# A change to a kernel

A Trainium2 kernel in raw Bass. Each change is traced through the code before it is run; then its result is given, and at the end why.

## The inputs

From the reference program:

~~~python
kernel_name = 'mk_conv_preact_d4_conv_nchw64_r2_9d4c15'
~~~

The reference program's inputs, by name, type and shape:

~~~text
x: float32 [2, 32, 64, 64]
L0_conv_conv_w: float32 [32, 32, 3, 3]
L0_conv_off_w: float32 [18, 32, 3, 3]
L0_conv_off_b: float32 [18]
L0_conv_mask_w: float32 [9, 32, 3, 3]
L0_conv_mask_b: float32 [9]
L0_conv_gamma: float32 [32]
L0_conv_beta: float32 [32]
L1_conv_weight: float32 [32, 32, 1, 1]
L1_conv_alpha_x: float32 []
L1_conv_alpha_w: float32 []
L2_conv_offset_w: float32 [18, 32, 3, 3]
L2_conv_offset_b: float32 [18]
L2_conv_deform_w: float32 [32, 32, 3, 3]
L2_conv_deform_b: float32 [32]
L3_conv_w1: float32 [32, 32]
L3_conv_b1: float32 [32]
L3_conv_w2: float32 [32, 32]
L3_conv_b2: float32 [32]
L3_conv_w3: float32 [32, 32]
L3_conv_b3: float32 [32]
~~~

## The kernel

This version passes the check below. Parts that the changes do not touch are left out, as marked.

~~~python
import concourse.bass as bass
from concourse import mybir
from contextlib import ExitStack
F32 = mybir.dt.float32
BF16 = mybir.dt.bfloat16
I32 = mybir.dt.int32
U32 = mybir.dt.uint32
ALU = mybir.AluOpType
ACT = mybir.ActivationFunctionType
AXIS_X = mybir.AxisListType.X
B, C, H, W = 2, 32, 64, 64
N = H * W
TAPS = 9
P = 128
TILES = N // P
# ... lines 16 to 19 left out
BLK = 512
NBLK = N // BLK
CORNERS = 4
# ... lines 23 to 29 left out
DEFORMS = 2
SLOTS = 4
# ... lines 32 to 35 left out
BAND_PAIRS = BANDS // 2
ROW_SETS = BAND_ROWS // 4
# ... lines 38 to 41 left out
TILE_AT = {1 + 5 * i // 4: i for i in range(GATHERED[0])}
PAIRS = TILES // 2
KEY_QUADS = TILES // 4
FIRST_MERGED = 4
MERGED = (PAIRS - FIRST_MERGED) // 2
MAXIMA = 32
SCORED = [4, 5, 5, 5, 5, 4, 4, 0]
MERGED_SCORED = [3, 7, 3, 7, 3, 6, 3, 0]
LAST_SCORED = [0, 0, 6, 7, 7, 7, 5, 0]
NONE_SCORED = [0] * 8
FIRST_FILLS = 16
FILLS_BESIDE = [[0, 1, 2], [3, 4, 5], [6, 7, 8], [9, 10], [11, 12], [13, 14], [15], []]
SCORED_BESIDE = [0, 0, 0, 4, 8, 8, 12, 0]
FILLS = FIRST_FILLS + NBLK - 2
SCORES, SUMS, FREE, SAMPLES = 0, 4, 5, 7
def build(nc, x, off_w, off_b, conv_w, gamma, beta, l1_w, l1_ax, l1_aw, off2_w, off2_b, conv2_w, conv2_b,
          w123, b123, out):
    ctx = ExitStack()
    with ctx:
        def sb(name, shape, dt=F32):
            return ctx.enter_context(nc.sbuf_tensor(name, shape, dt))
        def sem(name):
            return ctx.enter_context(nc.semaphore(name))
        quad_table = [[nc.dram_tensor(f"quad_table_{d}_{b}", [QPIX, CORNERS * C], F32, kind="Internal").ap()
                       for b in range(B)] for d in range(DEFORMS)]
        pos_dram = [[nc.dram_tensor(f"positions_{b}_{h}", [P, BLK], F32, kind="Internal").ap() for h in range(2)]
                    for b in range(B)]
        band_dram = [nc.dram_tensor(f"bands_{k}", [P, BLK], F32, kind="Internal").ap() for k in range(3)]
        xs = sb("x_state", [B * C, N])
        x_of = [xs[C * b:C * b + C, :] for b in range(B)]
# ... lines 72 to 74 left out
        at = 2 * TAPS * CHUNK
        far_corners = y_all[:, at:at + 2 * TAPS * CORNERS * C].rearrange("p (b n) -> p b n", b=B)
        at += 2 * TAPS * CORNERS * C
# ... lines 78 to 89 left out
        work = sb("probs_and_weighted", [P, 4 * BLK + CORNERS * TAPS * C])
        keys = [work[:, KEY_QUADS * P * b:KEY_QUADS * P * (b + 1)] for b in range(B)]
        weighted = work[:, 4 * BLK:4 * BLK + CORNERS * TAPS * C]
        tile_data = sb("tile_data", [P, SLOTS * TAPS * CORNERS * C + B * TILES * TAPS * CORNERS])
        gathered = tile_data[:, 0:SLOTS * TAPS * CORNERS * C].rearrange("p (u n) -> p u n", u=SLOTS)
        corner_w = tile_data[:, SLOTS * TAPS * CORNERS * C:].rearrange("p (t k) -> p t k", t=B * TILES)
# ... lines 96 to 100 left out
        band_cols = sb("band_columns", [P, BAND_PAIRS + ROW_SETS])
# ... lines 102 to 104 left out
        row_w = tile_data[:, SLOTS * TAPS * CORNERS * C:]
# ... lines 106 to 111 left out
        minus_x = sb("minus_x", [P, 1])
# ... lines 113 to 122 left out
        conv_w_sb = [sb(f"conv_w_{d}", [3 * C, 3, C]) for d in range(DEFORMS)]
        col = sb("columns", [B * C, 3])
# ... lines 125 to 141 left out
        psum = ctx.enter_context(nc.psum_tensor("psum", [P, 8, BLK], F32))
# ... lines 143 to 163 left out
        band_x, band_id = ([y_all[:, (2 * u + k) * chunk:(2 * u + k + 1) * chunk].rearrange("p (t n) -> p t n", t=3)
# ... lines 165 to 186 left out
        convs_turned = sem("convs_turned"); offs_ready = sem("offs_ready"); indexed = sem("indexed")
        rows_turned = sem("rows_turned"); rows_copied = sem("rows_copied")
# ... lines 189 to 202 left out
        far_stored = sem("far_stored"); far_gathers = [sem(f"far_gathers_{b}") for b in range(B)]
        reach_ready = sem("reach_ready"); reach_turned = sem("reach_turned"); reach_known = sem("reach_known")
        affine_ready = sem("affine_ready"); conv_stat = sem("conv_stats_done")
        conv_rep_loaded = sem("conv_rep_loaded"); stack_made = sem("stack_made"); band_steps = sem("band_steps")
        bands_made = sem("bands_made"); bands_dumped = sem("bands_dumped"); bands_turned = sem("bands_turned")
        bands_cleared = sem("bands_cleared")
        bands_copied = sem("bands_copied"); bands_loaded = [sem(f"bands_loaded_{u}") for u in range(2)]
        first_bands = sem("first_bands_loaded")
        band_dist_x = sem("band_dist_x"); band_hat_x = sem("band_hat_x"); band_dist_y = sem("band_dist_y")
        band_hat_y = sem("band_hat_y"); selected = sem("bands_selected"); band_rows = sem("band_rows_done")
        band_prods = sem("band_products"); band_convs = sem("band_convs"); parts_copied = sem("conv_parts_copied")
        parts_added = sem("conv_parts_added"); dense_read = sem("dense_read")
        gathers = [sem(f"gathers_{u}") for u in range(SLOTS)]
        tile_steps = sem("tile_steps"); samples = sem("samples_ready"); turned = sem("samples_turned")
        vals_ready = sem("vals_ready"); outs = sem("outs_done"); outs_read = sem("outs_read")
        bn_out = sem("bn_out")
        l1_g = sem("l1_g"); l1_signs = sem("l1_signs"); l1_tanh = sem("l1_tanh"); l1_mm = sem("l1_mm")
        block_stat = sem("block_stats"); relu_added = sem("relu_added"); l1_added = sem("l1_added"); finished_stat = sem("finished_stats")
        l1w_tanh = sem("l1w_tanh"); l1w_ready = sem("l1w_ready")
        g3_ready = sem("g3_ready"); filled = sem("bank_filled"); high_taken = sem("high_taken"); fill_read = sem("fill_read")
        weights_spread = sem("weights_spread"); rest_cols = sem("rest_columns"); q_ready = sem("q_ready")
        chunk_scored = sem("chunk_scored"); maxed = sem("maxed"); nm_steps = sem("nm_steps")
        nm_ready = sem("nm_ready"); nm_mm = sem("nm_mm"); nm_rows = sem("nm_rows")
        scored = sem("scores_ready"); probs_ready = sem("probs_ready"); summed = sem("sums_done")
        sums_copied = sem("sums_copied"); sum_steps = sem("sum_steps"); residuals = sem("residuals_added")
        x_final = sem("x_final")
        block = ctx.enter_context(nc.Block())
        SHIFTS = [(sy, sx, [(dy, dx) for dy in range(2) for dx in range(2)
                            if (dy == 1 or sy == 0) and (dx == 1 or sx == 0)]) for sy in range(2) for sx in range(2)]
        N_CONST = 16 * (9 * DEFORMS + 11)
        NM_STEPS, SUM_STEPS = 5, 6
        def lin(n, scale=1, off=0):
            var, step, start = n
            if isinstance(var, int):
                return (var * step + start) * scale + off
            return var * (step * scale) + (start * scale + off)
# ... lines 239 to 243 left out
        IMAGE = [slice(C * b, C * b + C) for b in range(B)]
        def pair_of(i):
            return (i, 1, 0)
        def slot_of(b, pair, u):
            var, step, start = pair
# ... lines 249 to 253 left out
        def tile_no(b, pair, u):
            var, step, start = pair
            return (var, 2 * step, 2 * start + FIRST_OF[b] + u)
# ... lines 257 to 262 left out
        def fill_bank(b, n):
            if isinstance(n, tuple):
                return SAMPLES if b else FREE + 1
            return SAMPLES if b else SCORES + n % 4
        def beside_tile(t):
            c = sum(SCORED_BESIDE[:t])
            return FILLS_BESIDE[t], range(c, c + SCORED_BESIDE[t])
        FILL_AT = [(NBLK - 2, d) for d in range(1, KEY_QUADS)] + [(NBLK - 1, d) for d in range(KEY_QUADS)]
        PARTS_BANK, ADDED_BANK, TURNED_BANK = 3, 4, 4
        def mix_bank(b, ky):
            return 3 * b + ky
        TURN_BANK = (6, 7)
        OUT_BANK = 6
        ROW_BANK = 4
        def rows_at(value, size=1):
            return slice(value, value + size) if isinstance(value, int) else bass.ds(value, size)
        def merged_pair(j, t):
            var, step, start = j
            return (var, 2 * step, 2 * start + FIRST_MERGED + t // 2), t % 2
        QUADS_READY = (5, 4)
        def quad_write(op, q, d, b, on_scalar=False, y0=0, y1=H):
            dy, dx = q // 2, q % 2
            dst = quads[C * q:C * q + C, b, 0:GRID * PITCH].rearrange("p (y x) -> p y x", x=PITCH)
            dst = dst[:, 1 - dy + y0:1 - dy + y1, 1 - dx:1 - dx + W]
            src = x_of[b].rearrange("p (y x) -> p y x", x=W)[:, y0:y1, :]
            n = NORM_2 if d else NORM_0
            scale, bias = norm[IMAGE[b], n, 0:1], norm[IMAGE[b], n, 1:2]
            if on_scalar:
                return op(dst, src, ACT.Identity, scale=scale, bias=bias)
            return op(dst, src, scale, bias, ALU.mult, ALU.add)
        def taken(b, fills):
            var, stp, start = fills
            if not isinstance(var, int):
                return (var, stp, start - 6 * (b + 1))
# ... lines 297 to 311 left out
        def _(sp):
            for h in range(2):
                for b in range(B):
                    here = slice(N // 2 * h, N // 2 * (h + 1))
                    sp.dma_start(x_of[b][:, here], x[b].rearrange("c h w -> c (h w)")[:, here]).then_inc(x_loaded[h], 16)
# ... lines 317 to 325 left out
            for d, w in enumerate((conv_w, conv2_w)):
                sp.dma_start(conv_w_sb[d][:, :, :], w.rearrange("g p o -> p g o")).then_inc(consts_loaded, 16)
            for j, v in enumerate((gamma, beta)):
                sp.dma_start(col[0:C, j:j + 1], v).then_inc(consts_loaded, 16)
            for b in range(B):
                sp.dma_start(col[IMAGE[b], 2:3], conv2_b).then_inc(consts_loaded, 16)
# ... lines 332 to 357 left out
            def store_rows(b):
                for g0, g1 in ((0, 3), (3, 6), (6, 9)):
                    t0, t1 = 4 * g0, min(4 * g1, QTILES)
                    sp.wait_ge(rows_copied, 9 * b + g1)
# ... lines 362 to 368 left out
            sp.wait_ge(indexed, 1)
            sp.wait_ge(rows_turned, 9)
            sp.wait_ge(bands_turned, BAND_PAIRS)
            for m in range(STEPS // 3):
                if m == 1:
                    store_rows(1)
                    sp.wait_ge(indexed, B)
                    sp.wait_ge(rows_turned, 9 * B)
                if m >= 2:
                    sp.wait_ge(selected, 3 * (m - 1))
                    sp.wait_ge(band_hat_y, 3 * (m - 1))
                for taps, loaded in (((0, 1), first_bands), ((1, 3), bands_loaded[0])) if m == 0 else (((0, 3), bands_loaded[m % 2]),):
                    row, held = C * (4 - DENSE + m // 3) + 6 * (m % 3) + 2 * taps[0], taps[1] - taps[0]
                    for k, dst, from_x in ((0, band_x, 1), (2, band_id, 0), (1, band_y, 0)):
                        src = bass.AP(band_dram[k].tensor, (row + from_x) * BLK, [[0, P], [2 * BLK, held], [1, BLK]])
                        sp.dma_start(dst[m % 2][:, taps[0]:taps[1], :], src).then_inc(loaded, 16)
            for b in range(B):
                sp.wait_ge(x_final, NBLK * (b + 1))
                sp.dma_start(out[b].rearrange("c h w -> c (h w)"), x_of[b]).then_inc(out_stored, 16)
            sp.wait_ge(out_stored, 16 * B)
        @block.gpsimd
        def _(pool):
# ... lines 391 to 434 left out
            for b in range(B):
                const(pool.iota(minus_x[W * b:W * b + W, :], [[0, 1]], base=-1, channel_multiplier=-1,
# ... lines 437 to 448 left out
            for j in range(BANDS):
                const(pool.memset(band_cols[W * (j % 2):W * (j % 2) + W, j // 2:j // 2 + 1], float(j)))
            for r in range(4):
                const(pool.iota(band_cols[C * r:C * r + C, BAND_PAIRS:], [[-4, ROW_SETS]], base=-r, channel_multiplier=0,
                                allow_small_or_imprecise_dtypes=True), consts_made)
            def gather(table, out, rows, done):
                for k in range(TAPS):
                    pool.indirect_dma_start(
                        out=out[:, k * CORNERS * C:(k + 1) * CORNERS * C], out_offset=None, in_=table,
                        in_offset=bass.IndirectOffsetOnAxis(ap=index_u[:, rows, k:k + 1], axis=0),
                    ).then_inc(done, 16)
            def far_table():
# ... lines 461 to 463 left out
                stored, part_of = 0, QPIX * CORNERS * C // P // 4
# ... lines 465 to 471 left out
                for b in range(B):
                    for q in range(CORNERS):
                        dy, dx = q // 2, q % 2
                        for y in range(0, H, 8):
                            at = ((y + 1 - dy) * PITCH + 1 - dx) * CORNERS * C + C * q
                            dst = bass.AP(quad_table[0][b].tensor, at,
                                          [[CORNERS * C, W], [PITCH * CORNERS * C, 8], [1, C]])
# ... lines 479 to 482 left out
            for d in range(DEFORMS):
# ... lines 484 to 501 left out
                for b in range(B):
                    pool.wait_ge(rows_stored[1][b], 48)
                    if b == 0:
                        pool.wait_ge(index_ready, 1)
                        for u in range(SLOTS):
                            gather(quad_table[1][b], gathered[:, u, :], u, gathers[u])
                    with pool.Fori(1 if b == 0 else 0, GATHERED[b] // SLOTS) as i:
                        for u in range(SLOTS):
                            await_samples((i, SLOTS, FIRST_OF[b] + u - SLOTS))
                            gather(quad_table[1][b], gathered[:, u, :], u, gathers[u])
        @block.vector
        def _(v):
# ... lines 514 to 558 left out
            def indices(b):
# ... lines 560 to 565 left out
                cw = corner_w[:, mine, :].rearrange("p t (k y x) -> p (t k) y x", k=TAPS, y=2)
# ... lines 567 to 571 left out
                v.scalar_tensor_tensor(index_f[:, mine, :], ff[:, :, :, 0], float(PITCH), ff[:, :, :, 1],
                                       ALU.mult, ALU.add).then_inc(indexed, 1)
                v.wait_ge(indexed, b + 1)
# ... lines 575 to 616 left out
            def weigh_rows(n, b, ky):
# ... lines 618 to 622 left out
                v.tensor_tensor(
                    out4, psum[:, mix_bank(b, ky), 0:TAP3].rearrange("p (k j c) -> p k j c", k=3, c=C),
                    corner_w[:, rows_at(at), 3 * ROWS4 * ky:3 * ROWS4 * (ky + 1)]
# ... lines 626 to 646 left out
            def far_setup():
# ... lines 648 to 656 left out
                for b in range(B):
# ... lines 658 to 672 left out
                    cw = corner_w[:, mine, :].rearrange("p t (k y x) -> p (t k) y x", k=TAPS, y=2)
# ... lines 674 to 682 left out
            def far_pair(n):
                for b in range(B):
                    v.wait_ge(far_gathers[b], lin(n, 16 * TAPS, 16 * TAPS))
                for b in range(B):
                    at = lin(n, 1, TILES * b + 1)
                    last = v.tensor_copy(index_u[:, b, :], index_f[:, rows_at(at), :].rearrange("p a k -> p (a k)"))
                last.then_inc(far_index, 1)
                for b in range(B):
# ... lines 691 to 693 left out
                    v.tensor_tensor(
                        MIXED[b].rearrange("p (q k c) -> p k q c", q=CORNERS, c=C),
                        far_corners[:, b, :].rearrange("p (k q c) -> p k q c", k=TAPS, q=CORNERS),
                        corner_w[:, rows_at(at), :].rearrange("p a (k q) -> p (a k) q", q=CORNERS)
                        [:, :, :, None].to_broadcast([P, TAPS, CORNERS, C]), ALU.mult).then_inc(weighed[b], 3)
# ... lines 699 to 701 left out
            def l0_group_stats(g):
                var, stp, start = g
                v.wait_ge(l0_outs_read, lin(g, 4, 4))
                v.bn_stats(conv_stats[:, :, :].rearrange("p j k -> p (j k)")[:, rows_at(lin(g, 6), 6)],
                           g2[:, rows_at(lin(g, BLK), BLK)]).then_inc(conv_stat, 1)
            def sample_l0():
# ... lines 708 to 710 left out
                        near_pair((0, 0, t))
                    with v.Fori(1, GROUPS) as g:
                        for t in range(4):
                            near_pair((g, 4, t))
                        l0_group_stats((g, 1, -1))
                with v.If(near == 0):
                    far_setup()
                    for t in range(4):
                        far_pair((0, 0, t))
                    with v.Fori(1, GROUPS) as g:
                        for t in range(4):
                            far_pair((g, 4, t))
                        l0_group_stats((g, 1, -1))
                l0_group_stats((0, 0, GROUPS - 1))
            def corner_products(n, cols, corners_of):
                wait(v, samples, lin(n))
                v.tensor_tensor(
                    weighted[:, :].rearrange("p (q k c) -> p k q c", q=CORNERS, c=C),
                    corners_of.rearrange("p (k q c) -> p k q c", k=TAPS, q=CORNERS),
                    corner_w[:, rows_at(cols), :].rearrange("p a (k q) -> p (a k) q", q=CORNERS)
                    [:, :, :, None].to_broadcast([P, TAPS, CORNERS, C]), ALU.mult).then_inc(tile_steps, 1)
            def corner_sums(n, u):
                v.wait_ge(tile_steps, lin(n, 2, 1))
                half = 2 * TAPS * C
                v.tensor_tensor(weighted[:, 0:half], weighted[:, 0:half], weighted[:, half:2 * half], ALU.add)\
                    .then_inc(tile_steps, 1)
                v.wait_ge(tile_steps, lin(n, 2, 2))
                wait(v, turned, lin(n, 1, -1))
                v.tensor_tensor(sampled[:, u, :], weighted[:, 0:half // 2], weighted[:, half // 2:half], ALU.add)\
                    .then_inc(samples, 1)
            def weight_corners(b, pair, u):
                var, stp, start = pair
                slot, turn = slot_of(b, pair, u)
                v.wait_ge(gathers[slot], lin(turn, 16 * TAPS, 16 * TAPS))
                own = lin((var, 2 * stp, 2 * start + FIRST_OF[b] + u))
                v.tensor_copy(index_u[:, slot, :], index_f[:, rows_at(own + SLOTS), :].rearrange("p a k -> p (a k)"))
                corner_products(tile_no(b, pair, u), own, gathered[:, slot, :])
            def sum_corners(b, pair, u):
                corner_sums(tile_no(b, pair, u), u)
            def finish(b, pair, u):
                v.wait_ge(outs, lin(tile_no(b, pair, u), 1, 1))
                var, stp, start = pair
                at = lin((var, 2 * stp, 2 * start + u), P)
                here = slice(at, at + P) if isinstance(at, int) else bass.ds(at, P)
                v.scalar_tensor_tensor(x_of[b][:, here], psum[IMAGE[b], SAMPLES, 3 * P:4 * P], col[IMAGE[b], 2:3], x_of[b][:, here],
                                       ALU.add, ALU.add).then_inc(outs_read, 1)
            def finished_block_stats(b, j):
                var, stp, start = j
                v.wait_ge(outs_read, lin((var, stp, start + FIRST_OF[b] // 4), 4, 4))
                kept = stats[IMAGE[b], :, :].rearrange("p j k -> p (j k)")
                v.bn_stats(kept[:, rows_at(lin(j, 6), 6)], x_of[b][:, rows_at(lin(j, BLK), BLK)])\
                    .then_inc(finished_stat, 1)
            def place_bands():
                at, over = [0], band_floor
                def band_step(ins):
                    at[0] += 1
                    ins.then_inc(band_steps, 1)
                    v.wait_ge(band_steps, at[0])
                v.wait_ge(convs_copied, 2)
# ... lines 770 to 778 left out
                band_step(v.tensor_tensor(band_no, over, band_no, ALU.is_gt))
                band_step(v.tensor_tensor(band_no, over, band_no, ALU.subtract))
                v.scalar_tensor_tensor(band_frac, band_no, -float(SPAN), band_pos, ALU.mult, ALU.add)\
                    .then_inc(bands_made, 1)
                for q in range(3):
                    mine = slice(C * q, C * q + C)
                    last = v.tensor_copy(stack[mine, :], ident[mine, mine])
                last.then_inc(stack_made, 1)
            def select_bands(n):
                v.wait_ge(band_hat_x, n + 1)
                v.wait_ge(*((bands_loaded[n // 3 % 2], 48 * (n // 6 + 1)) if n else (first_bands, 48)))
                if n >= 2:
                    v.wait_ge(band_rows, ROW_SETS * (n - 1))
                for j in range(BAND_PAIRS):
                    last = v.scalar_tensor_tensor(band_sel[:, n % 2, j, :], band_id[n // 3 % 2][:, n % 3, :],
                                                  band_cols[:, j:j + 1], band_x[n // 3 % 2][:, n % 3, :],
                                                  ALU.is_equal, ALU.mult)
                last.then_inc(selected, 1)
            def weigh_bands(n, m):
                v.wait_ge(band_rows, ROW_SETS * n + m + 1)
                v.wait_ge(band_hat_y, n + 1)
                if n:
                    v.wait_ge(band_convs, n)
                v.tensor_tensor(band_prod[:, m, :], psum[:, m, :], hat_y[n % 2][:, m, :], ALU.mult).then_inc(band_prods, 1)
            def finish_dense(i):
                v.wait_ge(parts_added, i + 1)
                j = NBLK - DENSE + i
                here = slice(BLK * j, BLK * j + BLK)
                v.scalar_tensor_tensor(x_of[0][:, here], psum[0:C, ADDED_BANK, :], col[0:C, 2:3], x_of[0][:, here],
                                       ALU.add, ALU.add).then_inc(dense_read, 1)
                v.wait_ge(dense_read, i + 1)
                kept = stats[IMAGE[0], :, :].rearrange("p j k -> p (j k)")
                v.bn_stats(kept[:, 6 * j:6 * j + 6], x_of[0][:, here]).then_inc(finished_stat, 1)
            def dense_and_tiles():
                select_bands(0)
                before = None
                for n in range(STEPS):
# ... lines 816 to 830 left out
                    if tile is not None:
                        weight_corners(0, pair_of(tile // 2), tile % 2)
                        sum_corners(0, pair_of(tile // 2), tile % 2)
                    if before is not None:
                        finish(0, pair_of(before // 2), before % 2)
# ... lines 836 to 841 left out
            def add_relu():
                for q in range(4):
                    here = slice(N // 4 * q, N // 4 * (q + 1))
                    v.wait_ge(bn_out, q + 1)
                    v.tensor_tensor(xs[:, here], xs[:, here], ys[:, here], ALU.add).then_inc(relu_added, 1)
# ... lines 847 to 852 left out
            def l1_normed():
# ... lines 854 to 856 left out
                for b in range(B):
                    for q in range(4):
                        last = v.tensor_scalar(l1_normed_q[C * q:C * q + C, b, :], x_of[b][:, N // 4 * q:N // 4 * (q + 1)],
                                               norm[IMAGE[b], NORM_1, 0:1], norm[IMAGE[b], NORM_1, 1:2],
# ... lines 861 to 866 left out
            def l1_add_out():
                done = []
                for h in range(2):
                    v.wait_ge(l1_mm, B + h + 1)
                    for q in range(4):
                        j = 2 * q + h
                        here = slice(BLK * j, BLK * j + BLK)
                        v.tensor_tensor(xs[:, here], xs[:, here], psum[0:B * C, j, :], ALU.add).then_inc(l1_added, 1)
# ... lines 875 to 880 left out
            def l3_variance():
                v.wait_ge(finished_stat, NBLK)
                v.bn_aggr(mv[IMAGE[0], NORM_3, 0:2], stats[IMAGE[0], 0:NBLK, :]).then_inc(var_ready, 1)
            def l3_normed():
                n, rows = NORM_3, IMAGE[0]
# ... lines 886 to 891 left out
                v.tensor_scalar(g2[0:C, :], x_of[0], norm[rows, n, 0:1], norm[rows, n, 1:2], ALU.mult, ALU.add)\
                    .then_inc(g3_ready, 1)
            def read_fill(b, n, block=None):
# ... lines 895 to 898 left out
                here = slice(lo, lo + BLK) if isinstance(lo, int) else bass.ds(lo, BLK)
                fills = n if isinstance(n, tuple) else (0, 0, n + FILLS * b)
                bank = psum[:, fill_bank(b, n), :]
                if kind in "qk":
# ... lines 903 to 905 left out
                    dst = (qa if kind == "q" else ka)[b][:, here]
# ... lines 907 to 918 left out
            def prepare_image_1(j, s):
                n, rows = NORM_3 + 1, IMAGE[1]
# ... lines 921 to 960 left out
            def sum_part(b, j, k):
                q = queries(b, j)
                total, inverse, quotient = att_sum[:, 0, :], att_sum[0:C, 1, :], att_sum[IMAGE[b], 2, :]
# ... lines 964 to 973 left out
                else:
                    v.wait_ge(sum_steps, lin(q, SUM_STEPS, 6))
                    at = lin(j, BLK)
                    here = slice(at, at + BLK) if isinstance(at, int) else bass.ds(at, BLK)
                    v.tensor_tensor(x_of[b][:, here], x_of[b][:, here], quotient, ALU.add).then_inc(x_final, 1)
            def take_queries(b, j):
# ... lines 980 to 983 left out
                here = slice(at, at + BLK) if isinstance(at, int) else bass.ds(at, BLK)
                v.tensor_copy(q_now, q_rep[b][:, here]).then_inc(q_ready, 1)
            def attend(b, j, first=False, last=False, tiles=False, prepare=None, ahead=False):
# ... lines 987 to 994 left out
                for s in range(KEY_QUADS):
                    if prepare is not None:
                        prepare(s)
                    if tiles and s % 2 == 0 and s:
                        finish(1, *merged_pair(j, s // 2 - 1))
# ... lines 1000 to 1011 left out
                    if tiles and s == KEY_QUADS - 1:
                        finish(1, *merged_pair(j, 3))
# ... lines 1014 to 1051 left out
            for b in range(B):
                last = v.tensor_copy(stats[0:C, NBLK * b:NBLK * b + NBLK, :], conv_stats[IMAGE[b], :, :])
            step(last)
            normalise(NORM_BN, IMAGE[0], stats[0:C, :, :], (col[0:C, 0:1], col[0:C, 1:2]))
            for b in range(B):
                last = v.tensor_copy(bn_affine[IMAGE[b], :], norm[0:C, NORM_BN, :])
# ... lines 1058 to 1073 left out
                corners(b)
                indices(b)
                if b == 0:
                    place_bands()
            dense_and_tiles()
            first = (0, 0, 0)
            for t in range(2 * FIRST_MERGED):
                if t == 0:
                    l3_variance()
                weight_corners(1, pair_of(t // 2), t % 2)
                sum_corners(1, pair_of(t // 2), t % 2)
                if t == 0:
                    l3_normed()
                else:
                    finish(1, pair_of((t - 1) // 2), (t - 1) % 2)
                    fills, chunks = beside_tile(t - 1)
                    for n in fills:
                        read_fill(0, n)
                    largest(0, first, chunks)
                if t == 4:
                    finished_block_stats(1, (0, 0, 0))
            take_queries(0, first)
            negated(0, first)
            finish(1, pair_of(FIRST_MERGED - 1), 1)
            finished_block_stats(1, (0, 0, 1))
            attention(0)
            attention(1)
        @block.scalar
        def _(act):
            act.preload_act_table(ACT.Sqrt)
            act.wait_ge(consts_made, 1)
            def deviation(n, rows):
                act.wait_ge(var_ready, n + 1)
                act.activation(mv[rows, n, 2:3], mv[rows, n, 1:2], ACT.Sqrt, bias=eps[rows, :]).then_inc(dev_ready, 1)
# ... lines 1108 to 1115 left out
            def copy_offsets(b):
                for h in range(2):
                    act.wait_ge(convs, 2 * b + h + 1)
                    act.activation(flat_0[:, b, h, :], psum[:, 2 * b + h, :], ACT.Identity).then_inc(convs_copied, 1)
                    if b == 1 and h == 0:
                        copy_bands()
            def copy_offsets_0(b, h):
                act.wait_ge(l0_convs, 2 * b + h + 1)
                act.activation(flat_0[:, b, h, :], psum[:, 2 * b + h, :], ACT.Identity).then_inc(l0_copied, 1)
# ... lines 1125 to 1128 left out
            def copy_image():
                act.wait_ge(img_turned, B)
                for m in range(2):
                    act.activation(img_t[:, 2 * C + BLK * m:2 * C + BLK * (m + 1)], psum[:, 4 + m, :], ACT.Identity)\
                        .then_inc(img_ready, 1)
            def hats_y(b):
                mine = slice(TILES * TAPS * b, TILES * TAPS * (b + 1))
                act.wait_ge(in_rows_ready, b + 1)
                act.activation(in_rows_off[:, mine], in_rows[:, mine], ACT.Abs, bias=row_shift[:, 4:5])\
                    .then_inc(off_rows_ready, 1)
                for j in range(ROWS4):
                    last = act.activation(row_dist[:, mine, j], in_rows[:, mine], ACT.Abs, bias=row_shift[:, j:j + 1])
# ... lines 1141 to 1145 left out
                act.activation(flat, flat, ACT.Relu, scale=-1.0, bias=ones[:, 0:1]).then_inc(hats_y_ready, 1)
            def distances_x(n):
# ... lines 1148 to 1151 left out
                act.activation(hat_x[:, u, :, :], pos_bc[:, m % 2, :, P * u:P * u + P], ACT.Abs, bias=minus_x[:, :])\
                    .then_inc(dist_x, 1)
            def hats_x(n):
                act.wait_ge(dist_x, n + 1)
                flat = hat_x[:, n % 2, :, :].rearrange("p k n -> p (k n)")
                act.activation(flat, flat, ACT.Relu, scale=-1.0, bias=ones[:, 0:1]).then_inc(hat_x_ready, 1)
            def take_vals(n, b):
                act.wait_ge(l0_sample_turned[b], n + 1)
                act.activation(vals[:, b, :], psum[0:3 * C, TURN_BANK[b], 0:TAP3], ACT.Identity).then_inc(l0_vals[b], 1)
            def take_outs(n):
                act.wait_ge(l0_outs, n + 1)
                act.activation(g2[:, P * n:P * n + P], psum[0:B * C, OUT_BANK, TAP3:TAP3 + P], ACT.Identity)\
                    .then_inc(l0_outs_read, 1)
            def sample_l0():
                act.preload_act_table(ACT.Abs)
                for n in range(TILES):
                    if n + 2 < TILES:
                        distances_x(n + 2)
                        hats_x(n + 2)
                    for b in range(B):
                        take_vals(n, b)
                    take_outs(n)
            def rows(b):
                if b:
                    act.wait_ge(rows_stored[1][b - 1], 48)
                for g in range(9):
                    act.wait_ge(rows_turned, 9 * b + g + 1)
                    m = min(4, QTILES - 4 * g)
                    act.activation(quad_rows[:, 4 * g:4 * g + m, :].rearrange("p t e -> p (t e)"),
                                   psum[:, ROW_BANK + (9 * b + g) % 4, 0:m * P], ACT.Identity).then_inc(rows_copied, 1)
            def tile(b, pair, u):
                n = tile_no(b, pair, u)
                act.wait_ge(turned, lin(n, 1, 1))
                act.activation(vals[:, u, :], psum[0:3 * C, SAMPLES, 0:3 * P], ACT.Identity)\
                    .then_inc(vals_ready, 1)
            def copy_bands():
                for j in range(BAND_PAIRS):
                    act.wait_ge(bands_turned, j + 1)
                    width = BAND_ROWS * C
                    halves = [(slice(0, P), width)] if j < BAND_PAIRS - 1 else \
                        [(slice(0, W), width), (slice(W, P), width - 2 * C)]
                    for part_of, width in halves:
                        last = act.activation(band_img[part_of, j, 0:width], psum[part_of, TURNED_BANK + j, 0:width],
                                              ACT.Identity)
                    last.then_inc(bands_copied, 1)
            def hats_of_bands(x, y):
                if x < STEPS:
                    act.wait_ge(*((bands_loaded[x // 3 % 2], 48 * (x // 6 + 1)) if x else (first_bands, 48)))
                    across = band_x[x // 3 % 2][:, x % 3, :]
                    act.activation(across, across, ACT.Abs, bias=minus_x[:, :]).then_inc(band_dist_x, 1)
                if 0 <= y < STEPS:
                    act.wait_ge(*((bands_loaded[y // 3 % 2], 48 * (y // 6 + 1)) if y else (first_bands, 48)))
                    if y >= 2:
                        act.wait_ge(band_prods, ROW_SETS * (y - 1))
                    for m in range(ROW_SETS):
                        last = act.activation(hat_y[y % 2][:, m, :], band_y[y // 3 % 2][:, y % 3, :], ACT.Abs,
                                              bias=band_cols[:, BAND_PAIRS + m:BAND_PAIRS + m + 1])
                    last.then_inc(band_dist_y, 1)
                if x < STEPS:
                    act.wait_ge(band_dist_x, x + 1)
                    act.activation(across, across, ACT.Relu, scale=-1.0, bias=ones[:, 0:1]).then_inc(band_hat_x, 1)
                if 0 <= y < STEPS:
                    act.wait_ge(band_dist_y, y + 1)
                    down = hat_y[y % 2].rearrange("p m n -> p (m n)")
                    act.activation(down, down, ACT.Relu, scale=-1.0, bias=ones[:, 0:1]).then_inc(band_hat_y, 1)
            def copy_parts(i):
                act.wait_ge(band_convs, TAPS * (i + 1))
                act.activation(conv_parts, psum[0:3 * C, PARTS_BANK, :], ACT.Identity).then_inc(parts_copied, 1)
            def dense_and_tiles():
                act.preload_act_table(ACT.Abs)
                hats_of_bands(0, -1)
                hats_of_bands(1, 0)
                for n in range(STEPS):
                    hats_of_bands(n + 2, n + 1)
                    if TILE_AT.get(n - 1) is not None:
                        before = TILE_AT[n - 1]
                        tile(0, pair_of(before // 2), before % 2)
                    if n % TAPS == 0 and n:
                        copy_parts(n // TAPS - 1)
                copy_parts(DENSE - 1)
            def l1_tanh_and_sign(b):
                act.wait_ge(l1_g, b + 1)
                act.activation(l1_tanh_q[:, b, :], l1_normed_q[:, b, :], ACT.Tanh, scale=alpha[:, 0:1])
                act.activation(l1_sign_q[:, b, :], l1_normed_q[:, b, :], ACT.Sign).then_inc(l1_tanh, 1)
            def take_fill(b, n, block=None):
                kind, at = ("q", None) if block is not None else fill_kind(n)
# ... lines 1238 to 1242 left out
                here = slice(lo, lo + BLK) if isinstance(lo, int) else bass.ds(lo, BLK)
# ... lines 1244 to 1246 left out
                if kind == "q":
                    act.activation(q_rep[b][:, here], bank, ACT.Identity)
                act.activation((qa if kind == "q" else ka)[b][:, here], bank, ACT.Identity).then_inc(high_taken, 1)
            def l3_residual():
                act.wait_ge(g3_ready, 1)
                act.activation(x_of[0], x_of[0], ACT.Identity, scale=one_more[IMAGE[0], :],
                               bias=norm[IMAGE[0], NORM_3, 1:2]).then_inc(residuals, 1)
            def prepare_image_1(j, s):
                n, rows = NORM_3 + 1, IMAGE[1]
                if (j, s) == (NBLK - 2, 0):
                    deviation(n, rows)
                for k in range(4):
                    quarter = slice(N // 4 * k, N // 4 * (k + 1))
                    if (j, s) == (NBLK - 2, 1 + k // 2):
                        act.wait_ge(norm_ready, n + 1)
                        act.wait_ge(filled, FILLS)
                        act.activation(g2[0:C, quarter], x_of[1][:, quarter], ACT.Identity, scale=norm[rows, n, 0:1],
                                       bias=norm[rows, n, 1:2]).then_inc(g3_ready, 1)
                if (j, s) in FILL_AT:
                    take_fill(1, FILL_AT.index((j, s)))
                if j == NBLK - 1 and 3 <= s < 7:
                    quarter = slice(N // 4 * (s - 3), N // 4 * (s - 2))
                    act.wait_ge(g3_ready, 5)
                    act.activation(x_of[1][:, quarter], x_of[1][:, quarter], ACT.Identity, scale=one_more[rows, :],
                                   bias=norm[rows, n, 1:2]).then_inc(residuals, 1)
            def copy_sums(b, j):
                var, stp, start = j
                act.wait_ge(summed, lin((var, stp, start + NBLK * b), KEY_QUADS, KEY_QUADS))
                act.activation(att_halves[:, 0, :], psum[0:2 * C, SUMS, :], ACT.Identity)
                act.activation(att_halves[:, 1, :], psum[2 * C:4 * C, SUMS, :], ACT.Identity).then_inc(sums_copied, 1)
            def maxima_row(b, j):
                var, stp, start = j
                act.wait_ge(nm_mm, lin((var, stp, start + NBLK * b), 1, 1))
                act.activation(nm_row[:, :], psum[:, FREE, :], ACT.Identity).then_inc(nm_rows, 1)
# ... lines 1281 to 1332 left out
            deviation(NORM_BN, IMAGE[0])
# ... lines 1334 to 1336 left out
            for q in range(4):
                here = slice(N // 4 * q, N // 4 * (q + 1))
                act.activation(ys[:, here], g2[:, here], ACT.Relu, scale=bn_affine[:, 0:1], bias=bn_affine[:, 1:2])\
# ... lines 1340 to 1348 left out
            deviation(NORM_3, IMAGE[0])
            for t in range(2 * FIRST_MERGED):
                tile(1, pair_of(t // 2), t % 2)
# ... lines 1352 to 1359 left out
        def _(pe):
# ... lines 1361 to 1384 left out
            def turn_image(b):
                picked = ident[:, :].rearrange("p (q c) -> p q c", q=CORNERS)[:, 0:CORNERS:2, :]
# ... lines 1387 to 1427 left out
            def convolve_0(n):
                for b in range(B):
                    pe.wait_ge(l0_vals[b], n + 1)
                for g in range(3):
                    for b in range(B):
                        last = pe.matmul(psum[C * b:C * b + C, OUT_BANK, TAP3:TAP3 + P], conv_w_sb[0][:, g, :],
# ... lines 1434 to 1462 left out
            def rows(b):
                if b:
                    pe.wait_ge(bands_copied, BAND_PAIRS)
                for g in range(9):
                    wait(pe, rows_copied, 9 * b + g - 3)
                    for t in range(4 * g, min(4 * g + 4, QTILES)):
                        last = pe.transpose(psum[:, ROW_BANK + (9 * b + g) % 4, P * (t - 4 * g):P * (t - 4 * g) + P],
                                            quads[:, b, P * t:P * t + P], ident[:, :])
                    last.then_inc(rows_turned, 1)
            def turn(b, pair, u):
                n = tile_no(b, pair, u)
                pe.wait_ge(samples, lin(n, 1, 1))
                wait(pe, outs_read, lin(n))
                for g in range(3):
                    last = pe.transpose(psum[0:3 * C, SAMPLES, P * g:P * g + P],
                                        sampled[:, u, 3 * C * g:3 * C * g + 3 * C], ident[:, :])
                last.then_inc(turned, 1)
            def convolve(b, pair, u):
                n = tile_no(b, pair, u)
                pe.wait_ge(vals_ready, lin(n, 1, 1))
                for g in range(3):
                    last = pe.matmul(psum[IMAGE[b], SAMPLES, 3 * P:4 * P], conv_w_sb[1][:, g, :],
                                     vals[:, u, P * g:P * g + P], start=g == 0, stop=g == 2)
                last.then_inc(outs, 1)
            def turn_bands():
                by_corner = ident[:, :].rearrange("p (q c) -> p q c", q=CORNERS)
                pe.wait_ge(rows_copied, 9)
                for j in range(BAND_PAIRS):
                    for band in (2 * j, 2 * j + 1):
                        part_of = slice(W * (band % 2), W * (band % 2) + W)
                        for r in range(0, BAND_ROWS, 2):
                            y = SPAN * band + r
                            if y >= GRID:
                                continue
                            at = y * PITCH + 1
                            last = pe.matmul(psum[part_of, TURNED_BANK + j, C * r:C * r + 2 * C]
                                             .rearrange("p (q c) -> p q c", q=2), quads[:, 0, at:at + W],
                                             by_corner[:, 0:CORNERS:2, :], start=True, stop=True)
                    last.then_inc(bands_turned, 1)
            def mix_bands(n, m):
                if m == 0:
                    pe.wait_ge(selected, n + 1)
# ... lines 1505 to 1523 left out
            def dense_and_tiles():
# ... lines 1525 to 1529 left out
                for n in range(STEPS):
# ... lines 1531 to 1534 left out
                    if before is not None:
                        turn(0, pair_of(before // 2), before % 2)
                    mix_bands(n, 2)
                    if before is not None:
                        convolve(0, pair_of(before // 2), before % 2)
# ... lines 1540 to 1544 left out
            def l1_products(b, k):
# ... lines 1546 to 1548 left out
                for h in range(2):
                    here = slice(BLK * h, BLK * h + BLK)
                    for q in range(4):
                        mine = slice(C * q, C * q + C)
                        last = pe.matmul(psum[IMAGE[b], 2 * q + h, :], l1_sb[mine, k, :], src[mine, b, here],
# ... lines 1554 to 1556 left out
            def fill(b, n, block=None):
# ... lines 1558 to 1566 left out
                if kind in "qk":
                    lo = lin(block, BLK)
                    here = slice(lo, lo + BLK) if isinstance(lo, int) else bass.ds(lo, BLK)
                    last = pe.matmul(psum[:, bank, :], w_rep[:, 0 if kind == "q" else 1, :, :].rearrange("p r c -> p (r c)"),
                                     g2[0:C + 1, here], start=True, stop=True)
# ... lines 1572 to 1583 left out
            def prepare_image_1(j, s):
                if (j, s) in FILL_AT:
                    n = FILL_AT.index((j, s))
                    if n == 0:
                        pe.wait_ge(outs_read, sum(GATHERED))
# ... lines 1589 to 1619 left out
            def attend(b, j, first=False, last=False, tiles=False, prepare=None, ahead=False):
# ... lines 1621 to 1628 left out
                for s in range(KEY_QUADS):
# ... lines 1630 to 1668 left out
                    if tiles and s % 2 == 1:
                        convolve(1, *merged_pair(j, s // 2))
# ... lines 1671 to 1702 left out
                turn_image(b)
            turn_reach()
            sample_l0()
            for k in range(2):
                for b in range(B):
                    l1_products(b, k)
            for b in range(B):
                offsets(b)
                turn_offsets(b)
                rows(b)
            pe.wait_ge(rows_copied, 9 * B)
            dense_and_tiles()
            for t in range(2 * FIRST_MERGED):
                turn(1, pair_of(t // 2), t % 2)
                convolve(1, pair_of(t // 2), t % 2)
                fills, chunks = beside_tile(t)
                if t == 0:
                    pe.wait_ge(g3_ready, 1)
                    pe.wait_ge(weights_spread, 1)
                    pe.wait_ge(dense_read, DENSE)
                for n in fills:
                    fill(0, n)
                if chunks and chunks[0] == 0:
                    pe.wait_ge(fill_read, NBLK + 1)
                score_chunks(0, first, chunks)
            turn_maxima(0, first)
            attention(0)
            attention(1)
def kernel(**inputs):
    import numpy as np
    import concourse.bacc as bacc
    from concourse.bass_utils import run_bass_kernel_spmd
    a = {k: np.asarray(v) for k, v in inputs.items()}
    off = np.concatenate([a["L0_conv_off_w"], a["L0_conv_mask_w"]], axis=0)
    arrays = {
        "x": a["x"],
# ... lines 1739 to 1760 left out
~~~

## The check

Each version is built for the chip and then run in the instruction-level simulator with its race detector on. The run must end, and the outputs must be finite and agree with the reference within bounds. A version can fail by a data race, a semaphore race, a deadlock, NaN or inf, wrong values, a read of memory that it has not written, or a refusal by the build. The simulator fills memory that was never written with NaN and refuses most reads of bytes that still belong to an earlier tile.

## Change 1, to the kernel above

~~~diff
--- before.py
+++ after.py
@@ -54,6 +54,7 @@
 SCORED_BESIDE = [0, 0, 0, 4, 8, 8, 12, 0]
 FILLS = FIRST_FILLS + NBLK - 2
 SCORES, SUMS, FREE, SAMPLES = 0, 4, 5, 7
+HATS = 5
 def build(nc, x, off_w, off_b, conv_w, gamma, beta, l1_w, l1_ax, l1_aw, off2_w, off2_b, conv2_w, conv2_b,
           w123, b123, out):
     ctx = ExitStack()
@@ -214,7 +215,7 @@
         parts_added = sem("conv_parts_added"); dense_read = sem("dense_read")
         gathers = [sem(f"gathers_{u}") for u in range(SLOTS)]
         tile_steps = sem("tile_steps"); samples = sem("samples_ready"); turned = sem("samples_turned")
-        vals_ready = sem("vals_ready"); outs = sem("outs_done"); outs_read = sem("outs_read")
+        vals_ready = sem("vals_ready"); weights_taken = sem("weights_taken"); outs = sem("outs_done"); outs_read = sem("outs_read")
         bn_out = sem("bn_out")
         l1_g = sem("l1_g"); l1_signs = sem("l1_signs"); l1_tanh = sem("l1_tanh"); l1_mm = sem("l1_mm")
         block_stat = sem("block_stats"); relu_added = sem("relu_added"); l1_added = sem("l1_added"); finished_stat = sem("finished_stats")
@@ -279,6 +280,9 @@
         def merged_pair(j, t):
             var, step, start = j
             return (var, 2 * step, 2 * start + FIRST_MERGED + t // 2), t % 2
+        def tile_weights(u):
+            at = 3 * P + TAPS * CORNERS * u
+            return psum[:, SAMPLES, at:at + TAPS * CORNERS]
         QUADS_READY = (5, 4)
         def quad_write(op, q, d, b, on_scalar=False, y0=0, y1=H):
             dy, dx = q // 2, q % 2
@@ -722,12 +726,13 @@
                             far_pair((g, 4, t))
                         l0_group_stats((g, 1, -1))
                 l0_group_stats((0, 0, GROUPS - 1))
-            def corner_products(n, cols, corners_of):
+            def corner_products(n, u, corners_of):
                 wait(v, samples, lin(n))
+                v.wait_ge(weights_taken, lin(n, 1, 1))
                 v.tensor_tensor(
                     weighted[:, :].rearrange("p (q k c) -> p k q c", q=CORNERS, c=C),
                     corners_of.rearrange("p (k q c) -> p k q c", k=TAPS, q=CORNERS),
-                    corner_w[:, rows_at(cols), :].rearrange("p a (k q) -> p (a k) q", q=CORNERS)
+                    tile_weights(u).rearrange("p (k q) -> p k q", q=CORNERS)
                     [:, :, :, None].to_broadcast([P, TAPS, CORNERS, C]), ALU.mult).then_inc(tile_steps, 1)
             def corner_sums(n, u):
                 v.wait_ge(tile_steps, lin(n, 2, 1))
@@ -744,7 +749,7 @@
                 v.wait_ge(gathers[slot], lin(turn, 16 * TAPS, 16 * TAPS))
                 own = lin((var, 2 * stp, 2 * start + FIRST_OF[b] + u))
                 v.tensor_copy(index_u[:, slot, :], index_f[:, rows_at(own + SLOTS), :].rearrange("p a k -> p (a k)"))
-                corner_products(tile_no(b, pair, u), own, gathered[:, slot, :])
+                corner_products(tile_no(b, pair, u), u, gathered[:, slot, :])
             def sum_corners(b, pair, u):
                 corner_sums(tile_no(b, pair, u), u)
             def finish(b, pair, u):
@@ -752,7 +757,7 @@
                 var, stp, start = pair
                 at = lin((var, 2 * stp, 2 * start + u), P)
                 here = slice(at, at + P) if isinstance(at, int) else bass.ds(at, P)
-                v.scalar_tensor_tensor(x_of[b][:, here], psum[IMAGE[b], SAMPLES, 3 * P:4 * P], col[IMAGE[b], 2:3], x_of[b][:, here],
+                v.scalar_tensor_tensor(x_of[b][:, here], psum[IMAGE[b], SAMPLES, 0:P], col[IMAGE[b], 2:3], x_of[b][:, here],
                                        ALU.add, ALU.add).then_inc(outs_read, 1)
             def finished_block_stats(b, j):
                 var, stp, start = j
@@ -791,7 +796,7 @@
                     v.wait_ge(band_rows, ROW_SETS * (n - 1))
                 for j in range(BAND_PAIRS):
                     last = v.scalar_tensor_tensor(band_sel[:, n % 2, j, :], band_id[n // 3 % 2][:, n % 3, :],
-                                                  band_cols[:, j:j + 1], band_x[n // 3 % 2][:, n % 3, :],
+                                                  band_cols[:, j:j + 1], psum[:, HATS + n % 2, :],
                                                   ALU.is_equal, ALU.mult)
                 last.then_inc(selected, 1)
             def weigh_bands(n, m):
@@ -1179,11 +1184,15 @@
                     m = min(4, QTILES - 4 * g)
                     act.activation(quad_rows[:, 4 * g:4 * g + m, :].rearrange("p t e -> p (t e)"),
                                    psum[:, ROW_BANK + (9 * b + g) % 4, 0:m * P], ACT.Identity).then_inc(rows_copied, 1)
+            def take_weights(n, u):
+                act.activation(tile_weights(u), corner_w[:, rows_at(n), :].rearrange("p a k -> p (a k)"), ACT.Identity)\
+                    .then_inc(weights_taken, 1)
             def tile(b, pair, u):
                 n = tile_no(b, pair, u)
                 act.wait_ge(turned, lin(n, 1, 1))
                 act.activation(vals[:, u, :], psum[0:3 * C, SAMPLES, 0:3 * P], ACT.Identity)\
                     .then_inc(vals_ready, 1)
+                take_weights(lin(n, 1, 2), u)
             def copy_bands():
                 for j in range(BAND_PAIRS):
                     act.wait_ge(bands_turned, j + 1)
@@ -1197,8 +1206,10 @@
             def hats_of_bands(x, y):
                 if x < STEPS:
                     act.wait_ge(*((bands_loaded[x // 3 % 2], 48 * (x // 6 + 1)) if x else (first_bands, 48)))
-                    across = band_x[x // 3 % 2][:, x % 3, :]
-                    act.activation(across, across, ACT.Abs, bias=minus_x[:, :]).then_inc(band_dist_x, 1)
+                    if x >= 2:
+                        act.wait_ge(selected, x - 1)
+                    across = psum[:, HATS + x % 2, :]
+                    act.activation(across, band_x[x // 3 % 2][:, x % 3, :], ACT.Abs, bias=minus_x[:, :]).then_inc(band_dist_x, 1)
                 if 0 <= y < STEPS:
                     act.wait_ge(*((bands_loaded[y // 3 % 2], 48 * (y // 6 + 1)) if y else (first_bands, 48)))
                     if y >= 2:
@@ -1219,8 +1230,12 @@
                 act.activation(conv_parts, psum[0:3 * C, PARTS_BANK, :], ACT.Identity).then_inc(parts_copied, 1)
             def dense_and_tiles():
                 act.preload_act_table(ACT.Abs)
+                act.wait_ge(rows_copied, 9 * B)
                 hats_of_bands(0, -1)
                 hats_of_bands(1, 0)
+                act.wait_ge(indexed, B)
+                for u in range(2):
+                    take_weights(u, u)
                 for n in range(STEPS):
                     hats_of_bands(n + 2, n + 1)
                     if TILE_AT.get(n - 1) is not None:
@@ -1481,7 +1496,7 @@
                 n = tile_no(b, pair, u)
                 pe.wait_ge(vals_ready, lin(n, 1, 1))
                 for g in range(3):
-                    last = pe.matmul(psum[IMAGE[b], SAMPLES, 3 * P:4 * P], conv_w_sb[1][:, g, :],
+                    last = pe.matmul(psum[IMAGE[b], SAMPLES, 0:P], conv_w_sb[1][:, g, :],
                                      vals[:, u, P * g:P * g + P], start=g == 0, stop=g == 2)
                 last.then_inc(outs, 1)
             def turn_bands():
~~~

### Trace

1. The diff, hunk by hunk.
 - `HATS = 5`: banks 5 and 6 get a new use.
 - New semaphore `weights_taken`.
 - `tile_weights(u)`: bank `SAMPLES` = 7, columns 384 + 36u to 420 + 36u, all 128 partitions.
 - `corner_products` waits `weights_taken` and multiplies by the PSUM copy instead of `corner_w`; its caller passes `u`.
 - `finish` reads bank 7 columns 0:128 instead of 384:512.
 - `select_bands` takes the x hat from bank 5 + n%2 instead of `band_x`.
 - ACT: new `take_weights`; `tile` ends with it for tile n+2.
 - `hats_of_bands` writes bank 5 + x%2 and waits `selected, x - 1` when x >= 2.
 - ACT `dense_and_tiles` waits `rows_copied, 9 * B` and `indexed, B`, then takes weights 0 and 1.
 - PE `convolve` writes bank 7 columns 0:128.

2. Are the new operands legal? `select_bands` has `band_id` in SBUF, one hat in PSUM and a scalar `band_cols`; `corner_products` has `gathered` in SBUF and one PSUM tensor. One PSUM tensor input per VectorE instruction is what the Trainium skill allows. ACT writes are fp32, and 384 + 72 = 456 is below 512. Legal.

3. Is anything still using banks 5 and 6 at the first hat? `rows` uses banks 4 to 7 and `turn_bands` starts at bank 4. PE `rows(1)` first waits `bands_copied, BAND_PAIRS`. ACT then waits `rows_copied` 18, so all those transposes and reads are complete. Dense mixing reads `psum[:, m, :]`, with parts in 3 and sums in 4. The later fill into bank 6 is behind `pe.wait_ge(dense_read, DENSE)` in PE order. Closed by those waits.

4. Hat reuse. x = 0 goes to bank 5 and x = 1 to bank 6, neither waiting. At ACT trip n = 0, x = 2 goes to bank 5 and waits `selected` 1, so `select_bands(0)` has read it. At n = 10, x = 12 goes to bank 5 and waits `selected` 11, which is `select_bands(10)`. The last hat, x = STEPS-1, follows the same rule. The reader waits `band_hat_x, n + 1`, and the Relu waits `band_dist_x, x + 1`. The hat bytes are ordered.

5. Can the new ACT wait close a cycle? ACT trip n needs selection n, which needs hat n (made two trips earlier) and `band_rows` for n-2. Those rows use selections already made, and older products need hat_y from earlier trips. `finish(before)` at vector trip n needs ACT `tile` later in ACT trip n, while selection n precedes that vector trip if selection runs one ahead, as `select_bands(0)` before the loop suggests. The selection line inside the loop is left out. No cycle shows in the printed lines.

6. Weight counts. Initial takes give `weights_taken` 1 and 2; tile 0 waits 1 and tile 1 waits 2. `tile` for tile n raises it to n + 3, so tile 2 waits 3, met after ACT handles tile 0. Tile 10 waits 11, met after tile 8. All increments are on ACT. The last `tile` takes two rows beyond the final tile; `corner_w` has B * TILES = 64 rows. GATHERED is left out; `index_f` already reads four rows past `own`, which suggests that two past fits if `index_f` has the same row count, but its shape is left out. Slot u is overwritten after `turned`, which follows `samples`, which follows the product that read the slot. The weight bytes themselves are ordered.

7. Does the output at 0:128 clash with the transposes at 0:384? `convolve` waits `vals_ready, n + 1`, so the ACT read is finished. The next `turn` waits `outs_read` at tile n, so `finish` has read columns 0:128. The first matmul has `start=g == 0`, which clears bits, not data, so weights at 384 survive. Bytes are fine here.

8. Which engines now touch bank 7 at once? In the code before, the chain was turn, vals read, convolve, finish, next turn, each behind the former's semaphore. Now ACT runs, for tile n:
 `act.activation(vals...).then_inc(vals_ready, 1)` and directly `take_weights(lin(n, 1, 2), u)`.
 PE `convolve` waits only `vals_ready, n + 1`. At tile 0, `vals_ready` = 1 releases the three matmuls into bank 7, partitions 0 to 31, columns 0 to 127. ACT at the same moment writes bank 7, partitions 0 to 127, columns 384 to 419. Does `weights_taken` reach PE? Only VectorE waits on it, at tile 2, and `convolve` of tile 0 does not follow that. Nothing orders the pair in either direction.

9. The Trainium skill, page PSUM, states that two different engines on one bank × 32-partition quadrant at once raise `PSUM_COLLISION`, at disjoint columns too, and that the chip neither arbitrates nor stalls. Columns 0:128 and 384:420 share bank 7, and quadrant 0 is common to both. Disjoint bytes do not close this.

10. Second pair: VectorE. At image 1, t = 1, the vector queue runs `weight_corners(1, ...)` for the next tile before `finish` of tile t-1. Its product waits `samples` at lin(n) and `weights_taken`, and then reads bank 7 columns 420:456 on all partitions. The same `samples` count releases PE `turn` of the previous tile, whose transposes write bank 7 partitions 0 to 95. ACT's read of the transposed samples may meet the product too. The gathers may delay the product, but no semaphore separates them. The former code read `corner_w` in SBUF here, so this exposure is new. Image 0 has the same form only where consecutive tiles overlap; step 8 applies to every tile.

11. Later use of bank 7: fills for image 1 come after `outs_read` reaches the total. The trailing ACT take is not named by that wait, but those fills sit in blocks NBLK-2 and on, where PE has probably consumed later ACT results; the deciding lines are left out.

12. Weighing. Hats, counts, output placement and liveness hold by the waits quoted. The weights placed in the samples' bank break its former one-engine-at-a-time chain. First met is ACT `take_weights` for tile 2 beside PE `convolve` of tile 0, which one semaphore increment releases together. The byte ranges are disjoint, so a detector that looks at bytes only would let it through; one that counts bank conflicts stops there. The forecast is a PSUM bank conflict, reported as a data race.

Verdict before the run: it fails with a data race (chance of passing: 36 in 100).

### Result

The version failed with a data race.

~~~text
PsumBankConflict: PSUM bank conflict (core 0): PE WRITE(psum) and the earlier Activation WRITE(psum) both use PSUM bank 7, partitions 0-31, and nothing orders them: the earlier instruction is Activation instruction #258 and engine PE is only synchronized with Activation instructions through #257.
Prior Instruction I-4681 : ACT Activation out=[dt.float32@psum_set+3968:[[4096, 128], [1, 36]]] in=[dt.float32@tile_data_set+4680:[[6912, 128], [1, 36]], 0, 1, 0] func=ActivationFunctionType.Identity  update:S[weights_taken]++1
Current Instruction I-7692 :  PE Matmult wait:S[vals_ready]>=1 out=[dt.float32@psum_set+3584:[[4096, 32], [1, 128]]] in=[dt.float32@vals_set:[[768, 96], [1, 128]], dt.float32@conv_w_1_set:[[96, 96], [1, 32]]] start_tensor_calc=True stop_tensor_calc=False tile_size=(128, 32) tile_position=(0, 0) 
~~~

## Trying a fix

Step 8 found it: Activation #258 is tile 0's `take_weights`, writing bank 7 from byte 3968, while `vals_ready` synchronizes PE's `convolve` only through #257. Step 10's VectorE pair needs closing too. Ordering both pairs keeps the weights in PSUM.

~~~diff
--- before.py
+++ after.py
@@ -729,5 +729,6 @@
             def corner_products(n, u, corners_of):
                 wait(v, samples, lin(n))
-                v.wait_ge(weights_taken, lin(n, 1, 1))
+                wait(v, outs, lin(n))
+                v.wait_ge(weights_taken, lin(n, 1, 2))
                 v.tensor_tensor(
                     weighted[:, :].rearrange("p (q k c) -> p k q c", q=CORNERS, c=C),
@@ -1191,7 +1192,7 @@
                 n = tile_no(b, pair, u)
                 act.wait_ge(turned, lin(n, 1, 1))
+                take_weights(lin(n, 1, 2), u)
                 act.activation(vals[:, u, :], psum[0:3 * C, SAMPLES, 0:3 * P], ACT.Identity)\
                     .then_inc(vals_ready, 1)
-                take_weights(lin(n, 1, 2), u)
             def copy_bands():
                 for j in range(BAND_PAIRS):
~~~

`vals_ready` now follows the take, so `convolve` does too. Each product waits for the previous tile's `outs` and, through count n + 2, for both initial takes; its own `samples` increment releases the next turn. In the printed loops the `outs` wait only precedes `finish`'s own by one tile's products and sums, so no cycle appears there. The merged loop's weighing lines are left out and could still deadlock, though passing is likelier. Chance of passing: 82 in 100.

The patched version passed the check.

The run confirms the patched order under the checker; it was not run on a chip. The patch cures the fault and keeps the weights in PSUM, giving up the next product's overlap with bank 7's transposes, copy and convolution. Neither hunk was tested alone. In the cause, "from byte 3968" is false: `psum_set+3968:[[4096, 128], [1, 36]]` counts fp32 elements, and 7 × 512 + 384 = 3968. The forecast guessed at the merged loop's left-out lines.

## Why change 1 failed

Two engines' accesses to one PSUM bank × quadrant need an order even when their bytes are disjoint. The message applies this rule, and the Trainium skill's PSUM page states it. Before the change `corner_w` stayed in SBUF, so these weights added no access to bank 7. A chip is exposed where the two writes overlap: by the skill page the hardware neither arbitrates nor stalls, raises an error and mostly drops the ScalarE write, here tile 2's weights.

The trace in hindsight. The forecast was right, and step 8 decided it. The result settles the doubt in step 12: the checker counts banks, not only bytes. Step 10's second pair was never reported by a run; the patched version orders it with the `outs` wait. Step 11's trailing take now precedes the last `vals_ready`, so the `outs_read` total covers it. Steps 5 and 6 rest partly on left-out lines: the selection call inside the loop, `GATHERED` and the shape of `index_f`.

To carry over. When a change puts new data into unused columns of a PSUM bank that other engines already use, check every new access against them by bank and quadrant, and check whether the semaphore they wait on is incremented by the new access or by an instruction ahead of it.
